# A change to a kernel

A Trainium2 kernel in Tile for eight cores. Each change is traced through the code before it is run; then its result is given, and at the end why.

## The kernel

This version passes the check below.

~~~python
import numpy as np
import ml_dtypes
import concourse.bass as bass
import concourse.tile as tile
from concourse import mybir
F32 = mybir.dt.float32
BF = mybir.dt.bfloat16
ET = mybir.EngineType
MAN = {ET.PE, ET.DVE, ET.Activation, ET.SP}
U32 = mybir.dt.uint32
ALU = mybir.AluOpType
ACT = mybir.ActivationFunctionType
AX = mybir.AxisListType
NB = 16
GB = 8
NG = 2
W = 46
S = 47
K = 16
C = 64
D = 128
L = 750
TW = GB * W
TS = GB * S
NJ = 16
STARTS = [max(0, 48 * j - 8) for j in range(15)] + [L - 64]
HB = GB // 2
HW = HB * W
P4 = TS // 4
def input_shard_spec():
    return {"x": (("core_a", "core_b", "hbm"), None, None)}
def _consts():
    bf = ml_dtypes.bfloat16
    ident = np.eye(128, dtype=np.float32)
    cen = ident - 1.0 / 128
    ones = np.ones((128, 1), np.float32) / 128
    msk = np.zeros((128, 8), np.float32)
    for b in range(8):
        msk[b * 16:(b + 1) * 16, b] = 1
    iota = np.tile(np.arange(8, dtype=np.float32)[None], (128, 1))
    perm = np.zeros((128, 48), np.float32)
    for kp in range(16):
        k = 2 * (kp % 8) + kp // 8
        perm[2 * k + 1, kp] = 1
        perm[2 * k, 32 + kp] = 1
    c = np.concatenate([ident, cen, ones, ones, msk, iota, perm], axis=1).astype(bf)
    sel = np.zeros((66, 16, 64), np.float32)
    p = np.arange(64)
    for kp in range(16):
        par, kk = kp // 8, kp % 8
        k = 2 * kk + par
        sel[kp, kp] = 1
        sel[32 + kp, kp] = 1
        sel[64, kp] = 1
        sel[65, kp] = k - p
    base = np.zeros((2, GB, W), np.float32)
    for w in range(W):
        base[0, :, w] = 16 * w - STARTS[w // 3]
    base[1] = 1
    pos = np.arange(S, dtype=np.float32)[:, None]
    div = np.exp(np.arange(0, D, 2, dtype=np.float32) * np.float32(-np.log(10000.0) / D))
    pe = np.zeros((S, D), np.float32)
    pe[:, 0::2] = np.sin(pos * div)
    pe[:, 1::2] = np.cos(pos * div)
    return c, sel.reshape(66, -1).astype(bf), base.reshape(2, -1).astype(bf), np.ascontiguousarray(pe.T)
def kernel(tc, ins, outs):
    nc = tc.nc
    x = ins["x"]
    out = outs[0]
    c_np, sel_np, base_np, pe_np = _consts()
    c_dr = nc.inline_tensor(c_np, "k_consts")
    sel_dr = nc.inline_tensor(sel_np, "k_sel")
    base_dr = nc.inline_tensor(base_np, "k_base")
    pe_dr = nc.inline_tensor(pe_np, "k_pe")
    with (
        tc.tile_pool(name="const", bufs=1) as cp,
        tc.tile_pool(name="work", bufs=2) as wp,
        tc.tile_pool(name="psA", bufs=4, space=bass.MemoryType.PSUM) as psA,
        tc.tile_pool(name="psB", bufs=4, space=bass.MemoryType.PSUM) as psB,
        tc.tile_pool(name="dram", bufs=2, space=bass.MemoryType.DRAM) as dp,
    ):
        pools = (psA, psB)
        def ps(shape, dt=F32, g=1):
            return pools[g].tile(shape, dt, tag="g", name="psg")
        xw, xb, R = [], [], []
        for g in range(NG):
            xw.append(cp.tile([W, GB, K * C], BF, name=f"xw{g}"))
            xb.append(cp.tile([128, HB, NJ, C], BF, name=f"xb{g}"))
            R.append(cp.tile([66, TW], BF, name=f"R{g}"))
        def load_xw(g):
            for h in range(2):
                b0 = g * GB + h * HB
                nc.sync.dma_start(
                    xw[g][:, h * HB:(h + 1) * HB, :],
                    x[b0:b0 + HB, 0:W * K, :].rearrange("b (w k) c -> w b (k c)", k=K))
        def load_xb(g):
            x0 = x[0:1, 0:1, :]
            for b in range(HB):
                for h in range(2):
                    bb = g * GB + h * HB + b
                    nc.sync.dma_start(
                        xb[g][h * 64:(h + 1) * 64, b, 1:15, :],
                        bass.AP(x0.tensor, bb * L * C + STARTS[1] * C, [[C, 64], [48 * C, 14], [1, C]]))
            for j in (0, 15):
                for h in range(2):
                    b0 = g * GB + h * HB
                    (nc.scalar if g == 0 else nc.sync).dma_start(
                        xb[g][h * 64:(h + 1) * 64, :, j, :],
                        x[b0:b0 + HB, STARTS[j]:STARTS[j] + 64, :].rearrange("b p c -> p b c"))
        warm = cp.tile([128, 512], BF)
        nc.vector.memset(warm[:], 0.0)
        for i in range(9):
            pw = ps([128, 512])
            nc.tensor.matmul(pw[:], lhsT=warm[:, 0:128], rhs=warm[:], start=True, stop=True)
        def fill(ap, reps):
            sh = list(ap.shape)
            n = 1
            for v in sh[1:]:
                n *= v
            rhs = warm[:, 0:n]
            if len(sh) == 3:
                rhs = rhs.rearrange("p (a b) -> p a b", a=sh[1])
            for _ in range(reps):
                nc.tensor.matmul(ap, lhsT=warm[:, 0:sh[0]], rhs=rhs, start=True, stop=True)
        load_xw(0)
        cst = cp.tile([128, 322], BF)
        nc.scalar.dma_start(cst[:], c_dr[:, :])
        ident = cst[:, 0:128]
        cen = cst[:, 128:256]
        ones1 = cst[:, 256:257]
        msk8 = cst[:, 258:266]
        iota8 = cst[:, 266:274]
        perm = cst[0:32, 274:322]
        wo = cp.tile([32, C * K], BF)
        nc.scalar.dma_start(wo[:], ins["L0_tok_w_off"].rearrange("o c k -> o (c k)"))
        boffr = cp.tile([32, 1], BF)
        nc.gpsimd.dma_start(boffr[:], ins["L0_tok_b_off"].rearrange("(o f) -> o f", f=1))
        sel = cp.tile([66, 16, 64], BF)
        nc.scalar.dma_start(sel[:], sel_dr[:, :].rearrange("p (k l) -> p k l", k=16))
        for g in range(NG):
            nc.vector.memset(R[g][0:64, :], 0.0)
            nc.gpsimd.dma_start(R[g][64:66, :], base_dr[:, :])
        wot = cp.tile([128, 8, 128], BF)
        nc.vector.memset(wot[:], 0.0)
        load_xb(0)
        load_xw(1)
        wd = cp.tile([128, C * K], BF)
        nc.gpsimd.dma_start(wd[:], ins["L0_tok_w_def"].rearrange("o c k -> o (c k)"))
        wqkv = cp.tile([128, 3, 128], BF)
        for i, n in enumerate(("Wq", "Wk", "Wv")):
            nc.gpsimd.dma_start(wqkv[:, i, :], ins["L0_attn_" + n][:, :])
        w1a = cp.tile([16, 256], BF)
        nc.gpsimd.dma_start(w1a[:], ins["L0_attn_W1"][:, :])
        pe_t = cp.tile([128, S], F32)
        nc.gpsimd.dma_start(pe_t[:], pe_dr[:, :])
        misc = cp.tile([13, 128], BF)
        nc.gpsimd.dma_start(misc[0:8, :], ins["L0_ffn_b1"][:, :])
        nc.gpsimd.dma_start(misc[8:9, :], ins["L0_ffn_sb1"].rearrange("(o f) -> o f", o=1))
        nc.gpsimd.dma_start(misc[9:10, :], ins["L0_tok_b_def"].rearrange("(o f) -> o f", o=1))
        nc.gpsimd.dma_start(misc[10:11, :], ins["L0_tok_cls_token"].rearrange("a o f -> (a o) f"))
        nc.gpsimd.dma_start(
            misc[11:12, :].rearrange("o (b h) -> o b h", h=16),
            ins["L0_attn_b1"].rearrange("(o f) -> o f", o=1).unsqueeze(1).broadcast_to([1, 8, 16]))
        nc.gpsimd.dma_start(
            misc[12:13, :].rearrange("o (b h) -> o b h", h=16),
            ins["L0_attn_W2"][:, :].unsqueeze(1).broadcast_to([1, 8, 16]))
        gwr = cp.tile([8, 128], BF)
        nc.gpsimd.dma_start(gwr[:], ins["L0_ffn_gate_w"][:, :])
        b2a = cp.tile([128, 128], BF)
        nc.gpsimd.memset(b2a[:], 0.0)
        nc.gpsimd.dma_start(b2a[0:8, :], ins["L0_ffn_b2"][:, :])
        nc.gpsimd.dma_start(b2a[32:33, :], ins["L0_ffn_sb2"].rearrange("(o f) -> o f", o=1))
        mhalf = cp.tile([128, 4], F32)
        nc.gpsimd.memset(mhalf[:], -0.5)
        w1 = cp.tile([128, 9, 128], BF)
        w2 = cp.tile([128, 9, 128], BF)
        cts = []
        for g in range(NG):
            ct = cp.tile([128, TS], BF, name=f"ct{g}")
            nc.gpsimd.memset(ct[:], 0.0)
            nc.gpsimd.memset(ct[32:33, :], 1.0)
            cts.append(ct)
        def load_ffn():
            nc.sync.dma_start(w1[:, 0:8, :], ins["L0_ffn_w1"].rearrange("e h f -> h e f"))
            nc.sync.dma_start(w1[:, 8, :], ins["L0_ffn_sw1"][:, :])
            nc.sync.dma_start(w2[:, 0:8, :], ins["L0_ffn_w2"].rearrange("e h f -> h e f"))
            nc.sync.dma_start(w2[:, 8, :], ins["L0_ffn_sw2"][:, :])
        boff = cp.tile([48, 1], F32)
        pt = ps([48, 1])
        nc.tensor.matmul(pt[:], lhsT=perm, rhs=boffr[:], start=True, stop=True)
        nc.vector.tensor_copy(boff[:], pt[:])
        wor = cp.tile([32, 8, 128], BF)
        nc.vector.tensor_copy(
            wor[:].rearrange("o kk (par c) -> o kk par c", par=2),
            wo[:].rearrange("o (c kk par) -> o kk par c", par=2, c=C))
        pt = ps([128, 8, 32], BF)
        for kk in range(8):
            nc.tensor.transpose(pt[:, kk, :], wor[:, kk, :], ident[0:32, 0:32])
        ptv = pt[:].rearrange("p kk (k q t) -> p kk q k t", q=2, t=2)
        for t in range(2):
            o0 = 0 if t == 1 else 32
            nc.vector.tensor_copy(
                wot[:, :, o0:o0 + 16].rearrange("p kk (q k) -> p kk q k", q=2), ptv[:, :, :, :, t])
        st = [dict(), dict()]
        def s_xpose(g):
            d = st[g]
            xT = d["xT"] = wp.tile([128, GB, 8, W], BF, tag="xT", name="xT")
            for b2 in range(GB // 2):
                pt = ps([128, 2, 8, W], BF, g)
                for i in range(2):
                    for kk in range(8):
                        nc.tensor.transpose(
                            pt[:, i, kk, :], xw[g][:, b2 * 2 + i, kk * 128:(kk + 1) * 128], ident[0:W, 0:W])
                if b2 % 2 == 0:
                    nc.scalar.copy(xT[:, b2 * 2:b2 * 2 + 2], pt[:])
                else:
                    nc.vector.tensor_copy(xT[:, b2 * 2:b2 * 2 + 2], pt[:])
                yield
        def s_off(g):
            d = st[g]
            xT = d["xT"]
            po = ps([128, GB, W], F32, g)
            fill(po[:], 5 if g == 0 else 3)
            for kk in range(8):
                nc.tensor.matmul(po[:], lhsT=wot[:, kk, :], rhs=xT[:, :, kk, :], start=(kk == 0), stop=(kk == 7))
            pof = po[:].rearrange("p b w -> p (b w)")
            r = R[g]
            ady = wp.tile([48, TW], F32, tag="ady", name="ady")
            nc.scalar.activation(ady[32:48, :], pof[32:48, :], ACT.Abs, bias=boff[32:48, :])
            nc.vector.tensor_scalar(r[0:16, :], pof[0:16, :], boff[0:16, :], None, op0=ALU.add)
            wyn = wp.tile([48, TW], BF, tag="wyn", name="wyn")
            nc.vector.tensor_scalar(wyn[32:48, :], ady[32:48, :], 1.0, 1.0, op0=ALU.min, op1=ALU.subtract)
            nc.vector.scalar_tensor_tensor(
                r[32:48, :], in0=pof[0:16, :], scalar=boff[0:16, :], in1=r[0:16, :], op0=ALU.add, op1=ALU.subtract)
            wyd = dp.tile([16, TW], BF, tag="wyd", name="wyd")
            nc.sync.dma_start(wyd[:], wyn[32:48, :])
            wyb = d["wyb"] = wp.tile([128, 8, TW], BF, tag="wyb", name="wyb")
            for par in range(2):
                nc.sync.dma_start(
                    wyb[par * 64:(par + 1) * 64],
                    wyd[par * 8:par * 8 + 8, :].unsqueeze(0).broadcast_to([64, 8, TW]))
            yield
        def s_hat(g):
            d = st[g]
            r = R[g]
            H = d["H"] = wp.tile([128, 16, HW], BF, tag="H", name="H")
            for k2 in range(8):
                pd = ps([128, 2, HW], F32, g)
                if k2 == 0:
                    fill(pd[:], 6 if g == 0 else 1)
                for i in range(2):
                    for h in range(2):
                        nc.tensor.matmul(
                            pd[h * 64:(h + 1) * 64, i, :], lhsT=sel[:, k2 * 2 + i, :],
                            rhs=r[:, h * HW:(h + 1) * HW], start=True, stop=True)
                ab = wp.tile([128, 2, HW], BF, tag="ab", name="ab", bufs=4)
                nc.scalar.activation(ab[:], pd[:], ACT.Abs)
                nc.vector.tensor_scalar(
                    H[:, k2 * 2:k2 * 2 + 2, :], ab[:], 1.0, 1.0, op0=ALU.min, op1=ALU.subtract)
                yield
        def s_interp(g):
            d = st[g]
            H, wyb = d["H"], d["wyb"]
            val = d["val"] = wp.tile([128, GB, 8, W], BF, tag="val", name="val")
            for b in range(HB):
                pv = [ps([128, 8, W], F32, g) for _ in range(2)]
                for j in range(NJ):
                    w0 = 3 * j
                    n = min(3, W - w0)
                    for h in range(2):
                        for par in range(2):
                            nc.tensor.matmul(
                                pv[h][par * 64:(par + 1) * 64, :, w0:w0 + n], lhsT=xb[g][h * 64:(h + 1) * 64, b, j, :],
                                rhs=H[h * 64:(h + 1) * 64, par * 8:par * 8 + 8, b * W + w0:b * W + w0 + n],
                                start=True, stop=True)
                for h in range(2):
                    bb = h * HB + b
                    nc.vector.tensor_tensor(val[:, bb], pv[h][:], wyb[:, :, bb * W:(bb + 1) * W], op=ALU.mult)
                yield
        def s_conv(g):
            d = st[g]
            val = d["val"]
            pc = ps([128, GB, W], F32, g)
            fill(pc[:], 2)
            for kk in range(8):
                nc.tensor.matmul(pc[:], lhsT=wdt[:, kk, :], rhs=val[:, :, kk, :], start=(kk == 0), stop=(kk == 7))
            h = d["h"] = wp.tile([128, GB, S], BF, tag="h", name="h")
            nc.gpsimd.tensor_copy(h[:, :, 0:1], clsc[:].unsqueeze(1).broadcast_to([128, GB, 1]))
            nc.vector.tensor_tensor(
                h[:, :, 1:S], pc[:], posb[:, 1:S].unsqueeze(1).broadcast_to([128, GB, W]), op=ALU.add)
            yield
        def s_ln(g, key):
            d = st[g]
            hf = d[key][:].rearrange("p b s -> p (b s)")
            pc = ps([128, TS], F32, g)
            fill(pc[:], 2)
            nc.tensor.matmul(pc[:], lhsT=cen, rhs=hf, start=True, stop=True)
            sq = wp.tile([128, TS], BF, tag="sq", name="sq")
            nc.scalar.activation(sq[:], pc[:], ACT.Square)
            xc = wp.tile([128, TS], BF, tag="xc", name="xc")
            nc.scalar.copy(xc[:], pc[:])
            yield
            pb = ps([128, TS], F32, g)
            fill(pb[:], 2)
            pvr = ps([P4, 4], F32, g)
            for j in range(4):
                nc.tensor.matmul(pvr[:, j:j + 1], lhsT=sq[:, j * P4:(j + 1) * P4], rhs=ones1, start=True, stop=True)
            ve = wp.tile([P4, 4], F32, tag="ve", name="ve")
            nc.vector.tensor_scalar(ve[:], pvr[:], 1e-5, None, op0=ALU.add)
            rs = wp.tile([P4, 4], BF, tag="rs", name="rs")
            nc.gpsimd.tensor_tensor(rs[:], ve[:], mhalf[0:P4, :], op=ALU.pow)
            yield
            fill(pb[:], 3)
            for j in range(4):
                nc.tensor.matmul(
                    pb[:, j * P4:(j + 1) * P4], lhsT=rs[:, j:j + 1].broadcast_to([P4, 128]),
                    rhs=ident[0:P4, 0:P4], start=True, stop=True)
            xn = d["xn"] = wp.tile([128, TS], BF, tag="xn", name="xn")
            nc.vector.tensor_tensor(xn[:], pb[:], xc[:], op=ALU.mult)
            yield
        def s_pre(g):
            d = st[g]
            xn = d["xn"]
            phq = ps([128, 2, 64], F32, g)
            for i in range(2):
                for b in range(GB):
                    nc.tensor.matmul(
                        phq[:, i, 0:S], lhsT=ublk[i][:, b * 128:(b + 1) * 128],
                        rhs=xn[:, b * S:(b + 1) * S], start=(b == 0), stop=(b == GB - 1))
            hqk = wp.tile([128, 2, S], BF, tag="hqk", name="hqk")
            nc.vector.tensor_copy(hqk[:, 0, :], phq[:, 0, 0:S])
            nc.vector.tensor_scalar(hqk[:, 1, :], phq[:, 1, 0:S], mcol[:, 11:12], None, op0=ALU.add)
            yield
            pp = ps([128, TS], F32, g)
            nc.tensor.matmul(pp[:], lhsT=amat[:], rhs=xn[:], start=True, stop=True)
            pT = wp.tile([128, TS], BF, tag="pT", name="pT")
            nc.scalar.copy(pT[:], pp[:])
            yield
            hid = wp.tile([128, S, S], BF, tag="hid", name="hid")
            pS = d["pS"] = ps([S, S, GB], F32, g)
            def est(ka, kb):
                for k in range(ka, kb):
                    nc.tensor.matmul(
                        pS[:, k, :], lhsT=hid[:, k, :], rhs=w2blk[:], start=False, stop=True, skip_group_check=True)
            for ci, k0 in enumerate(range(0, S, 10)):
                n = min(10, S - k0)
                pp2 = ps([128, 10, S], F32, g)
                nc.tensor.matmul(
                    pp2[:, 0:n, :], lhsT=ident, rhs=hqk[:, 0:1, :].broadcast_to([128, n, S]), start=True, stop=False)
                nc.tensor.matmul(
                    pp2[:, 0:n, :], lhsT=ident, rhs=hqk[:, 1, k0:k0 + n].unsqueeze(2).broadcast_to([128, n, S]),
                    start=False, stop=True)
                nc.scalar.activation(hid[:, k0:k0 + n, :], pp2[:, 0:n, :], ACT.Tanh)
                if ci == 1:
                    for b in range(GB):
                        nc.tensor.matmul(
                            pS[:, :, b], lhsT=pT[:, b * S:(b + 1) * S], rhs=xn[:, b * S:(b + 1) * S], start=(b == 0),
                            stop=False, skip_group_check=True)
                yield
                if ci >= 2:
                    est(k0 - 20, k0 - 10)
            est(30, 40)
            vsb = d["vsb"] = wp.tile([S, GB, 128], BF, tag="vsb", name="vsb")
            for q in range(2):
                pvv = ps([S, 4, 128], F32, g)
                for i in range(4):
                    b = q * 4 + i
                    nc.tensor.matmul(pvv[:, i, :], lhsT=xn[:, b * S:(b + 1) * S], rhs=wvt[:], start=True, stop=True)
                if q == 0:
                    est(40, 47)
                nc.scalar.copy(vsb[:, q * 4:q * 4 + 4, :], pvv[:])
            yield
        def s_soft(g):
            d = st[g]
            pS, vsb, h = d["pS"], d["vsb"], d["h"]
            pSv = pS[:].rearrange("q k b -> q b k")
            mx = wp.tile([S, GB], BF, tag="mx", name="mx")
            nc.vector.tensor_reduce(mx[:], pSv, axis=AX.X, op=ALU.max, negate=True)
            nc.tensor.matmul(
                pS[:], lhsT=ident[0:S, 0:S], rhs=mx[:].unsqueeze(1).broadcast_to([S, S, GB]), start=False, stop=True,
                skip_group_check=True)
            sd = wp.tile([S, GB, S], BF, tag="sd", name="sd")
            nc.scalar.activation(sd[:], pSv, ACT.Exp)
            yield
            sm = wp.tile([S, GB], F32, tag="sm", name="sm")
            nc.vector.tensor_reduce(sm[:], sd[:], axis=AX.X, op=ALU.add)
            rc = wp.tile([S, GB], F32, tag="rc", name="rc")
            nc.vector.reciprocal(rc[:], sm[:])
            at = wp.tile([S, GB, S], BF, tag="at", name="at")
            nc.vector.tensor_tensor(at[:], sd[:], rc[:].unsqueeze(2).broadcast_to([S, GB, S]), op=ALU.mult)
            yield
            pT2 = ps([S, GB, 64], BF, g)
            for b in range(GB):
                nc.tensor.transpose(pT2[:, b, 0:S], at[:, b, :], ident[0:S, 0:S])
            att = wp.tile([S, GB, S], BF, tag="att", name="att")
            nc.vector.tensor_copy(att[:], pT2[:, :, 0:S])
            yield
            pav = ps([128, GB, S], F32, g)
            for b in range(GB):
                nc.tensor.matmul(pav[:, b, :], lhsT=vsb[:, b, :], rhs=att[:, b, :], start=True, stop=True)
            h2 = d["h2"] = wp.tile([128, GB, S], BF, tag="h2", name="h2")
            nc.vector.tensor_tensor(h2[:], pav[:], h[:], op=ALU.add)
            yield
        def s_gate(g):
            d = st[g]
            xn = d["xn"]
            ct = cts[g]
            xnv = xn[:].rearrange("p (t j) -> p j t", j=4)
            pg = ps([P4, 4, 8], F32, g)
            for j in range(4):
                nc.tensor.matmul(pg[:, j, :], lhsT=xnv[:, j, :], rhs=gwt[:], start=True, stop=True)
            lg = wp.tile([P4, 4, 8], F32, tag="lg", name="lg")
            nc.vector.tensor_copy(lg[:], pg[:])
            yield
            m8 = wp.tile([P4, 4, 8], F32, tag="m8", name="m8")
            i8 = wp.tile([P4, 4, 8], U32, tag="i8", name="i8")
            for j in range(4):
                nc.vector.max(m8[:, j, :], lg[:, j, :])
            dl = wp.tile([P4, 4, 8], F32, tag="dl", name="dl")
            nc.vector.tensor_tensor(dl[:], lg[:], m8[:, :, 0:1].broadcast_to([P4, 4, 8]), op=ALU.subtract)
            ex = wp.tile([P4, 4, 8], F32, tag="ex", name="ex")
            nc.scalar.activation(ex[:], dl[:], ACT.Exp)
            for j in range(4):
                nc.vector.max_index(i8[:, j, :], m8[:, j, :], lg[:, j, :])
            yield
            if8 = wp.tile([P4, 4, 2], F32, tag="if8", name="if8")
            nc.vector.tensor_copy(if8[:], i8[:, :, 0:2])
            mk = wp.tile([P4, 4, 2, 8], F32, tag="mk", name="mk")
            nc.vector.tensor_tensor(
                mk[:], iota8[0:P4].unsqueeze(1).unsqueeze(1).broadcast_to([P4, 4, 2, 8]),
                if8[:].unsqueeze(3).broadcast_to([P4, 4, 2, 8]), op=ALU.is_equal)
            mks = wp.tile([P4, 4, 8], F32, tag="mks", name="mks")
            nc.vector.tensor_tensor(mks[:], mk[:, :, 0, :], mk[:, :, 1, :], op=ALU.add)
            yield
            em = wp.tile([P4, 4, 8], F32, tag="em", name="em")
            nc.vector.tensor_tensor(em[:], ex[:], mks[:], op=ALU.mult)
            sm = wp.tile([P4, 4], F32, tag="gsm", name="gsm")
            nc.vector.tensor_reduce(sm[:], em[:], axis=AX.X, op=ALU.add)
            nc.vector.tensor_scalar(sm[:], sm[:], 1e-20, None, op0=ALU.add)
            rc = wp.tile([P4, 4], F32, tag="grc", name="grc")
            nc.vector.reciprocal(rc[:], sm[:])
            cb = wp.tile([P4, 4, 8], BF, tag="cb", name="cb")
            nc.vector.tensor_tensor(cb[:], em[:], rc[:].unsqueeze(2).broadcast_to([P4, 4, 8]), op=ALU.mult)
            yield
            pct = ps([8, 4, 128], BF, g)
            for j in range(4):
                nc.tensor.transpose(pct[:, j, 0:P4], cb[:, j, :], ident[0:P4, 0:P4])
            nc.vector.tensor_copy(ct[0:8, :].rearrange("e (t j) -> e j t", j=4), pct[:, :, 0:P4])
            yield
        def s_moe(g):
            d = st[g]
            xn, h2 = d["xn"], d["h2"]
            ct = cts[g]
            h1 = wp.tile([128, 9, TS], BF, tag="h1", name="h1")
            py = ps([P4, 4, 128], F32, g)
            order = (8, 0, 1, 2, 3, 4, 5, 6, 7)
            def yacc(lv, rhs, start=False, stop=False):
                v = lv.rearrange("p (t j) -> p j t", j=4)
                for j in range(4):
                    nc.tensor.matmul(
                        py[:, j, :], lhsT=v[:, j, :], rhs=rhs, start=start and j == 0, stop=stop,
                        skip_group_check=True)
            done = []
            for e in order:
                pz = ps([128, TS], F32, g)
                nc.tensor.matmul(pz[:], lhsT=w1[:, e, :], rhs=xn[:], start=True, stop=True)
                nc.scalar.activation(h1[:, e, :], pz[:], ACT.Relu, bias=mcol[:, e:e + 1])
                if e < 8:
                    pcb = ps([128, TS], F32, 0)
                    nc.tensor.matmul(
                        pcb[:], lhsT=ident[:, e:e + 1].broadcast_to([128, 128]), rhs=ct[:], start=True, stop=True)
                    cbe = pcb[:]
                    nc.vector.tensor_tensor(h1[:, e, :], h1[:, e, :], cbe, op=ALU.mult)
                if e == 8:
                    yacc(h2[:].rearrange("p b s -> p (b s)"), ident, start=True)
                    yacc(ct[:], b2a[:])
                done.append(e)
                if len(done) > 2:
                    yacc(h1[:, done[-3], :], w2[:, done[-3], :])
                yield
            tail = done[-2:]
            for e in tail:
                yacc(h1[:, e, :], w2[:, e, :], stop=(e == 7))
                yield
            o = d["o"] = wp.tile([P4, 4, 128], BF, tag="o", name="o")
            nc.vector.tensor_copy(o[:, 0:2], py[:, 0:2])
            nc.scalar.copy(o[:, 2:4], py[:, 2:4])
            yield
        outv = out.rearrange("(r g b) s d -> g r (b s d)", r=8, g=NG)
        def s_send(g):
            o = st[g]["o"]
            every = cp.tile([P4, 8, 512], BF, name=f"every{g}")
            with tc.collective(replica_groups=[list(range(8))], shared_outs=[every[:]], sems=1) as cc:
                (recv,) = cc.sems
                inc = cc.remote_dma_broadcast_einops(
                    every[:], o[:].rearrange("p j d -> p (j d)"), remote_sem=recv, repeat="R p f -> S p R f")
                cc.wait_inc(recv, inc, acquire=[every[:]])
            nc.sync.dma_start(outv[g].rearrange("r (p f) -> p r f", p=P4), every[:])
            yield
        def chain(*gens):
            for gen in gens:
                yield from gen
        def run(gen):
            for _ in gen:
                pass
        def mix(*gens):
            live = list(gens)
            while live:
                for q in list(live):
                    if next(q, live) is live:
                        live.remove(q)
        with tc.manual_schedule(engines=MAN):
            run(s_xpose(0))
            wdt = cp.tile([128, 8, 128], BF)
            wdr = cp.tile([128, 8, 128], BF)
            nc.vector.tensor_copy(
                wdr[:].rearrange("o kk (par c) -> o kk par c", par=2),
                wd[:].rearrange("o (c kk par) -> o kk par c", par=2, c=C))
            run(s_off(0))
            run(s_hat(0))
            pt = ps([128, 8, 128], BF)
            for kk in range(8):
                nc.tensor.transpose(pt[:, kk, :], wdr[:, kk, :], ident)
            nc.vector.tensor_copy(wdt[:], pt[:])
            pt = ps([128, 13], BF)
            nc.tensor.transpose(pt[:], misc[:], ident[0:13, 0:13])
            mcol = cp.tile([128, 13], F32)
            nc.vector.tensor_copy(mcol[:], pt[:])
            posb = cp.tile([128, S], F32)
            nc.vector.tensor_scalar(posb[:], pe_t[:], mcol[:, 9:10], None, op0=ALU.add)
            clsc = cp.tile([128, 1], F32)
            nc.vector.tensor_scalar(clsc[:], pe_t[:, 0:1], mcol[:, 10:11], None, op0=ALU.add)
            w2blk = cp.tile([128, 8], BF)
            nc.vector.tensor_scalar(w2blk[:], msk8, mcol[:, 12:13], None, op0=ALU.mult)
            pa = ps([128, 128])
            nc.tensor.matmul(pa[:], lhsT=wqkv[:, 0, :], rhs=wqkv[:, 1, :], start=True, stop=True)
            amat = cp.tile([128, 128], BF)
            nc.scalar.activation(amat[:], pa[:], ACT.Copy, scale=float(D) ** -0.5)
            pt = ps([128, 128], BF)
            nc.tensor.transpose(pt[:], wqkv[:, 2, :], ident)
            wvt = cp.tile([128, 128], BF)
            nc.vector.tensor_copy(wvt[:], pt[:])
            pt = ps([128, 2, 16], BF)
            for i in range(2):
                nc.tensor.transpose(pt[:, i, :], w1a[:, i * 128:(i + 1) * 128], ident[0:16, 0:16])
            w1t = cp.tile([128, 2, 16], BF)
            nc.vector.tensor_copy(w1t[:], pt[:])
            ublk = []
            for i in range(2):
                pu = ps([128, 16])
                nc.tensor.matmul(pu[:], lhsT=wqkv[:, i, :], rhs=w1t[:, i, :], start=True, stop=True)
                ub = cp.tile([128, 8 * 144], BF, name=f"ublk{i}")
                nc.vector.memset(ub[:], 0.0)
                nc.vector.tensor_copy(
                    ub[:].rearrange("p (b f) -> p b f", f=144)[:, :, 0:16],
                    pu[:].unsqueeze(1).broadcast_to([128, 8, 16]))
                ublk.append(ub)
            pt = ps([128, 8], BF)
            nc.tensor.transpose(pt[:], gwr[:], ident[0:8, 0:8])
            gwt = cp.tile([128, 8], BF)
            nc.vector.tensor_copy(gwt[:], pt[:])
            run(s_xpose(1))
            load_xb(1)
            run(s_off(1))
            load_ffn()
            mix(s_interp(0), s_hat(1))
            run(s_conv(0))
            mix(s_ln(0, "h"), s_interp(1))
            run(s_conv(1))
            mix(s_pre(0), s_ln(1, "h"))
            mix(chain(s_soft(0), s_ln(0, "h2")), s_pre(1))
            mix(chain(s_gate(0)), chain(s_soft(1)))
            mix(chain(s_moe(0)), chain(s_ln(1, "h2"), s_gate(1)))
            run(s_send(0))
            run(s_moe(1))
            run(s_send(1))
~~~

## The check

Each version is built for the chip and then run in the instruction-level simulator with its race detector on. The run must end, and the outputs must be finite and agree with the reference within bounds. A version can fail by a data race, a semaphore race, a deadlock, NaN or inf, wrong values, a read of memory that it has not written, or a refusal by the build. The simulator fills memory that was never written with NaN and refuses most reads of bytes that still belong to an earlier tile. Tile gives a tile its slot at its first write; tiles of one tag take their slots in the order in which the code first writes them, while other ready work may be reordered; a deadlock over slots is found when the kernel is built. The race detector takes semaphore waits and drains, with what follows from them, as order. Queue order serves between TensorE's matmuls and transposes, except in the row-tile case below; on another engine it does not order a compute instruction's write after an earlier compute instruction's read, whatever the distance. It also counts as data races, when nothing orders them, two engines on one PSUM bank and 32-partition quadrant, reads included; two matmuls from different row tiles of one tiling mode into one bank and quadrant; and two Pool instructions in which different Q7 cores both read or both write the same 16 partitions, the cores being counted from each operand's start partition. A wait on an engine's compute instruction covers its earlier compute instructions. Most reads of SBUF or PSUM bytes last written under another tensor's name are refused, padding included.

## Change 1, to the kernel above

~~~diff
--- before.py
+++ after.py
@@ -43,7 +43,6 @@
         k = 2 * (kp % 8) + kp // 8
         perm[2 * k + 1, kp] = 1
         perm[2 * k, 32 + kp] = 1
-    c = np.concatenate([ident, cen, ones, ones, msk, iota, perm], axis=1).astype(bf)
     sel = np.zeros((66, 16, 64), np.float32)
     p = np.arange(64)
     for kp in range(16):
@@ -62,16 +61,18 @@
     pe = np.zeros((S, D), np.float32)
     pe[:, 0::2] = np.sin(pos * div)
     pe[:, 1::2] = np.cos(pos * div)
-    return c, sel.reshape(66, -1).astype(bf), base.reshape(2, -1).astype(bf), np.ascontiguousarray(pe.T)
+    c = np.concatenate([ident, cen, ones, ones, msk, iota, perm], axis=1).astype(bf)
+    pet = np.ascontiguousarray(pe.T).astype(np.float32).view(bf)
+    c = np.concatenate([c, pet], axis=1)
+    return c, sel.reshape(66, -1).astype(bf), np.concatenate([base.reshape(2, -1)] * 2, axis=1).astype(bf)
 def kernel(tc, ins, outs):
     nc = tc.nc
     x = ins["x"]
     out = outs[0]
-    c_np, sel_np, base_np, pe_np = _consts()
+    c_np, sel_np, base_np = _consts()
     c_dr = nc.inline_tensor(c_np, "k_consts")
     sel_dr = nc.inline_tensor(sel_np, "k_sel")
     base_dr = nc.inline_tensor(base_np, "k_base")
-    pe_dr = nc.inline_tensor(pe_np, "k_pe")
     with (
         tc.tile_pool(name="const", bufs=1) as cp,
         tc.tile_pool(name="work", bufs=2) as wp,
@@ -82,11 +83,12 @@
         pools = (psA, psB)
         def ps(shape, dt=F32, g=1):
             return pools[g].tile(shape, dt, tag="g", name="psg")
-        xw, xb, R = [], [], []
+        xw, xb = [], []
+        Rt = cp.tile([66, NG, TW], BF, name="Rt")
+        R = [Rt[:, 0, :], Rt[:, 1, :]]
         for g in range(NG):
             xw.append(cp.tile([W, GB, K * C], BF, name=f"xw{g}"))
             xb.append(cp.tile([128, HB, NJ, C], BF, name=f"xb{g}"))
-            R.append(cp.tile([66, TW], BF, name=f"R{g}"))
         def load_xw(g):
             for h in range(2):
                 b0 = g * GB + h * HB
@@ -104,7 +106,7 @@
             for j in (0, 15):
                 for h in range(2):
                     b0 = g * GB + h * HB
-                    (nc.scalar if g == 0 else nc.sync).dma_start(
+                    nc.sync.dma_start(
                         xb[g][h * 64:(h + 1) * 64, :, j, :],
                         x[b0:b0 + HB, STARTS[j]:STARTS[j] + 64, :].rearrange("b p c -> p b c"))
         warm = cp.tile([128, 512], BF)
@@ -123,7 +125,7 @@
             for _ in range(reps):
                 nc.tensor.matmul(ap, lhsT=warm[:, 0:sh[0]], rhs=rhs, start=True, stop=True)
         load_xw(0)
-        cst = cp.tile([128, 322], BF)
+        cst = cp.tile([128, 322 + 2 * S], BF)
         nc.scalar.dma_start(cst[:], c_dr[:, :])
         ident = cst[:, 0:128]
         cen = cst[:, 128:256]
@@ -131,28 +133,25 @@
         msk8 = cst[:, 258:266]
         iota8 = cst[:, 266:274]
         perm = cst[0:32, 274:322]
+        pe_t = cst[:, 322:322 + 2 * S].bitcast(F32)
         wo = cp.tile([32, C * K], BF)
         nc.scalar.dma_start(wo[:], ins["L0_tok_w_off"].rearrange("o c k -> o (c k)"))
         boffr = cp.tile([32, 1], BF)
         nc.gpsimd.dma_start(boffr[:], ins["L0_tok_b_off"].rearrange("(o f) -> o f", f=1))
         sel = cp.tile([66, 16, 64], BF)
         nc.scalar.dma_start(sel[:], sel_dr[:, :].rearrange("p (k l) -> p k l", k=16))
-        for g in range(NG):
-            nc.vector.memset(R[g][0:64, :], 0.0)
-            nc.gpsimd.dma_start(R[g][64:66, :], base_dr[:, :])
+        nc.vector.memset(Rt[0:64], 0.0)
+        nc.gpsimd.dma_start(Rt[64:66], base_dr[:, :].rearrange("p (g n) -> p g n", g=NG))
         wot = cp.tile([128, 8, 128], BF)
         nc.vector.memset(wot[:], 0.0)
-        load_xb(0)
-        load_xw(1)
         wd = cp.tile([128, C * K], BF)
-        nc.gpsimd.dma_start(wd[:], ins["L0_tok_w_def"].rearrange("o c k -> o (c k)"))
+        nc.scalar.dma_start(wd[:], ins["L0_tok_w_def"].rearrange("o c k -> o (c k)"))
         wqkv = cp.tile([128, 3, 128], BF)
         for i, n in enumerate(("Wq", "Wk", "Wv")):
-            nc.gpsimd.dma_start(wqkv[:, i, :], ins["L0_attn_" + n][:, :])
+            nc.scalar.dma_start(wqkv[:, i, :], ins["L0_attn_" + n][:, :])
+        load_xb(0)
         w1a = cp.tile([16, 256], BF)
         nc.gpsimd.dma_start(w1a[:], ins["L0_attn_W1"][:, :])
-        pe_t = cp.tile([128, S], F32)
-        nc.gpsimd.dma_start(pe_t[:], pe_dr[:, :])
         misc = cp.tile([13, 128], BF)
         nc.gpsimd.dma_start(misc[0:8, :], ins["L0_ffn_b1"][:, :])
         nc.gpsimd.dma_start(misc[8:9, :], ins["L0_ffn_sb1"].rearrange("(o f) -> o f", o=1))
@@ -172,6 +171,11 @@
         nc.gpsimd.dma_start(b2a[32:33, :], ins["L0_ffn_sb2"].rearrange("(o f) -> o f", o=1))
         mhalf = cp.tile([128, 4], F32)
         nc.gpsimd.memset(mhalf[:], -0.5)
+        ublk = []
+        for i in range(2):
+            ub = cp.tile([128, 8 * 144], BF, name=f"ublk{i}")
+            nc.vector.memset(ub[:], 0.0)
+            ublk.append(ub)
         w1 = cp.tile([128, 9, 128], BF)
         w2 = cp.tile([128, 9, 128], BF)
         cts = []
@@ -234,6 +238,8 @@
                 r[32:48, :], in0=pof[0:16, :], scalar=boff[0:16, :], in1=r[0:16, :], op0=ALU.add, op1=ALU.subtract)
             wyd = dp.tile([16, TW], BF, tag="wyd", name="wyd")
             nc.sync.dma_start(wyd[:], wyn[32:48, :])
+            if g == 0:
+                load_xw(1)
             wyb = d["wyb"] = wp.tile([128, 8, TW], BF, tag="wyb", name="wyb")
             for par in range(2):
                 nc.sync.dma_start(
@@ -342,15 +348,24 @@
                 for k in range(ka, kb):
                     nc.tensor.matmul(
                         pS[:, k, :], lhsT=hid[:, k, :], rhs=w2blk[:], start=False, stop=True, skip_group_check=True)
+            pre = wp.tile([128, 17, S], BF, tag="pre", name="pre")
+            for kk in ((30, 40), (40, 47)):
+                n = kk[1] - kk[0]
+                nc.gpsimd.tensor_tensor(
+                    pre[:, kk[0] - 30:kk[1] - 30, :], hqk[:, 0:1, :].broadcast_to([128, n, S]),
+                    hqk[:, 1, kk[0]:kk[1]].unsqueeze(2).broadcast_to([128, n, S]), op=ALU.add)
             for ci, k0 in enumerate(range(0, S, 10)):
                 n = min(10, S - k0)
-                pp2 = ps([128, 10, S], F32, g)
-                nc.tensor.matmul(
-                    pp2[:, 0:n, :], lhsT=ident, rhs=hqk[:, 0:1, :].broadcast_to([128, n, S]), start=True, stop=False)
-                nc.tensor.matmul(
-                    pp2[:, 0:n, :], lhsT=ident, rhs=hqk[:, 1, k0:k0 + n].unsqueeze(2).broadcast_to([128, n, S]),
-                    start=False, stop=True)
-                nc.scalar.activation(hid[:, k0:k0 + n, :], pp2[:, 0:n, :], ACT.Tanh)
+                if k0 < 30:
+                    pp2 = ps([128, 10, S], F32, g)
+                    nc.tensor.matmul(
+                        pp2[:, 0:n, :], lhsT=ident, rhs=hqk[:, 0:1, :].broadcast_to([128, n, S]), start=True, stop=False)
+                    nc.tensor.matmul(
+                        pp2[:, 0:n, :], lhsT=ident, rhs=hqk[:, 1, k0:k0 + n].unsqueeze(2).broadcast_to([128, n, S]),
+                        start=False, stop=True)
+                    nc.scalar.activation(hid[:, k0:k0 + n, :], pp2[:, 0:n, :], ACT.Tanh)
+                else:
+                    nc.scalar.activation(hid[:, k0:k0 + n, :], pre[:, k0 - 30:k0 - 30 + n, :], ACT.Tanh)
                 if ci == 1:
                     for b in range(GB):
                         nc.tensor.matmul(
@@ -423,12 +438,11 @@
             for j in range(4):
                 nc.vector.max_index(i8[:, j, :], m8[:, j, :], lg[:, j, :])
             yield
-            if8 = wp.tile([P4, 4, 2], F32, tag="if8", name="if8")
-            nc.vector.tensor_copy(if8[:], i8[:, :, 0:2])
+            if8 = i8[:, :, 0:2]
             mk = wp.tile([P4, 4, 2, 8], F32, tag="mk", name="mk")
             nc.vector.tensor_tensor(
                 mk[:], iota8[0:P4].unsqueeze(1).unsqueeze(1).broadcast_to([P4, 4, 2, 8]),
-                if8[:].unsqueeze(3).broadcast_to([P4, 4, 2, 8]), op=ALU.is_equal)
+                if8.unsqueeze(3).broadcast_to([P4, 4, 2, 8]), op=ALU.is_equal)
             mks = wp.tile([P4, 4, 8], F32, tag="mks", name="mks")
             nc.vector.tensor_tensor(mks[:], mk[:, :, 0, :], mk[:, :, 1, :], op=ALU.add)
             yield
@@ -437,55 +451,81 @@
             sm = wp.tile([P4, 4], F32, tag="gsm", name="gsm")
             nc.vector.tensor_reduce(sm[:], em[:], axis=AX.X, op=ALU.add)
             nc.vector.tensor_scalar(sm[:], sm[:], 1e-20, None, op0=ALU.add)
-            rc = wp.tile([P4, 4], F32, tag="grc", name="grc")
-            nc.vector.reciprocal(rc[:], sm[:])
             cb = wp.tile([P4, 4, 8], BF, tag="cb", name="cb")
-            nc.vector.tensor_tensor(cb[:], em[:], rc[:].unsqueeze(2).broadcast_to([P4, 4, 8]), op=ALU.mult)
+            nc.vector.tensor_tensor(cb[:], em[:], sm[:].unsqueeze(2).broadcast_to([P4, 4, 8]), op=ALU.divide)
             yield
             pct = ps([8, 4, 128], BF, g)
             for j in range(4):
                 nc.tensor.transpose(pct[:, j, 0:P4], cb[:, j, :], ident[0:P4, 0:P4])
             nc.vector.tensor_copy(ct[0:8, :].rearrange("e (t j) -> e j t", j=4), pct[:, :, 0:P4])
             yield
-        def s_moe(g):
-            d = st[g]
-            xn, h2 = d["xn"], d["h2"]
+        def yacc(d, lv, rhs, start=False, stop=False):
+            v = lv.rearrange("p (t j) -> p j t", j=4)
+            for j in range(4):
+                nc.tensor.matmul(
+                    d["py"][:, j, :], lhsT=v[:, j, :], rhs=rhs, start=start and j == 0, stop=stop,
+                    skip_group_check=True)
+        def s_moez(g, e, h1):
+            pz = ps([128, TS], F32, g)
+            nc.tensor.matmul(pz[:], lhsT=w1[:, e, :], rhs=st[g]["xn"][:], start=True, stop=True)
+            nc.scalar.activation(h1[:, e, :], pz[:], ACT.Relu, bias=mcol[:, e:e + 1])
+        def s_out(g):
+            d = st[g]
+            py = d["py"]
+            o = d["o"] = wp.tile([P4, 4, 128], BF, tag="o", name="o")
+            nc.vector.tensor_copy(o[:, 0:2], py[:, 0:2])
+            nc.scalar.copy(o[:, 2:4], py[:, 2:4])
+            yield
+        ORDER = (8, 0, 1, 2, 3, 4, 5, 6, 7)
+        def s_moe_bc(g):
+            d = st[g]
+            ct = cts[g]
+            cd = dp.tile([8, TS], BF, tag="cd", name="cd")
+            cB = d["cB"] = wp.tile([128, 8, TS], BF, tag="cB", name="cB", bufs=1)
+            nc.sync.dma_start(cd[:], ct[0:8, :])
+            nc.sync.dma_start(cB[:], cd[:].unsqueeze(0).broadcast_to([128, 8, TS]))
+            yield
+        def s_moe1(g):
+            d = st[g]
+            h1 = d["h1"] = wp.tile([128, 9, TS], BF, tag="h1", name="h1")
+            for e in ORDER:
+                s_moez(g, e, h1)
+                yield
+        def s_moe2(g):
+            d = st[g]
+            h1, cB = d["h1"], d["cB"]
+            d["py"] = ps([P4, 4, 128], F32, g)
+            yacc(d, d["h2"][:].rearrange("p b s -> p (b s)"), ident, start=True)
+            yacc(d, cts[g][:], b2a[:])
+            yacc(d, h1[:, 8, :], w2[:, 8, :])
+            yield
+            for e in range(8):
+                nc.vector.tensor_tensor(h1[:, e, :], h1[:, e, :], cB[:, e, :], op=ALU.mult)
+                yacc(d, h1[:, e, :], w2[:, e, :], stop=(e == 7))
+                yield
+        def s_moe_t(g):
+            d = st[g]
             ct = cts[g]
             h1 = wp.tile([128, 9, TS], BF, tag="h1", name="h1")
-            py = ps([P4, 4, 128], F32, g)
-            order = (8, 0, 1, 2, 3, 4, 5, 6, 7)
-            def yacc(lv, rhs, start=False, stop=False):
-                v = lv.rearrange("p (t j) -> p j t", j=4)
-                for j in range(4):
-                    nc.tensor.matmul(
-                        py[:, j, :], lhsT=v[:, j, :], rhs=rhs, start=start and j == 0, stop=stop,
-                        skip_group_check=True)
+            d["py"] = ps([P4, 4, 128], F32, g)
             done = []
-            for e in order:
-                pz = ps([128, TS], F32, g)
-                nc.tensor.matmul(pz[:], lhsT=w1[:, e, :], rhs=xn[:], start=True, stop=True)
-                nc.scalar.activation(h1[:, e, :], pz[:], ACT.Relu, bias=mcol[:, e:e + 1])
+            for e in ORDER:
+                s_moez(g, e, h1)
                 if e < 8:
                     pcb = ps([128, TS], F32, 0)
                     nc.tensor.matmul(
                         pcb[:], lhsT=ident[:, e:e + 1].broadcast_to([128, 128]), rhs=ct[:], start=True, stop=True)
-                    cbe = pcb[:]
-                    nc.vector.tensor_tensor(h1[:, e, :], h1[:, e, :], cbe, op=ALU.mult)
+                    nc.vector.tensor_tensor(h1[:, e, :], h1[:, e, :], pcb[:], op=ALU.mult)
                 if e == 8:
-                    yacc(h2[:].rearrange("p b s -> p (b s)"), ident, start=True)
-                    yacc(ct[:], b2a[:])
+                    yacc(d, d["h2"][:].rearrange("p b s -> p (b s)"), ident, start=True)
+                    yacc(d, ct[:], b2a[:])
                 done.append(e)
                 if len(done) > 2:
-                    yacc(h1[:, done[-3], :], w2[:, done[-3], :])
-                yield
-            tail = done[-2:]
-            for e in tail:
-                yacc(h1[:, e, :], w2[:, e, :], stop=(e == 7))
-                yield
-            o = d["o"] = wp.tile([P4, 4, 128], BF, tag="o", name="o")
-            nc.vector.tensor_copy(o[:, 0:2], py[:, 0:2])
-            nc.scalar.copy(o[:, 2:4], py[:, 2:4])
-            yield
+                    yacc(d, h1[:, done[-3], :], w2[:, done[-3], :])
+                yield
+            for e in done[-2:]:
+                yacc(d, h1[:, e, :], w2[:, e, :], stop=(e == 7))
+                yield
         outv = out.rearrange("(r g b) s d -> g r (b s d)", r=8, g=NG)
         def s_send(g):
             o = st[g]["o"]
@@ -527,7 +567,7 @@
             mcol = cp.tile([128, 13], F32)
             nc.vector.tensor_copy(mcol[:], pt[:])
             posb = cp.tile([128, S], F32)
-            nc.vector.tensor_scalar(posb[:], pe_t[:], mcol[:, 9:10], None, op0=ALU.add)
+            nc.vector.tensor_scalar(posb[:], pe_t, mcol[:, 9:10], None, op0=ALU.add)
             clsc = cp.tile([128, 1], F32)
             nc.vector.tensor_scalar(clsc[:], pe_t[:, 0:1], mcol[:, 10:11], None, op0=ALU.add)
             w2blk = cp.tile([128, 8], BF)
@@ -545,16 +585,12 @@
                 nc.tensor.transpose(pt[:, i, :], w1a[:, i * 128:(i + 1) * 128], ident[0:16, 0:16])
             w1t = cp.tile([128, 2, 16], BF)
             nc.vector.tensor_copy(w1t[:], pt[:])
-            ublk = []
             for i in range(2):
                 pu = ps([128, 16])
                 nc.tensor.matmul(pu[:], lhsT=wqkv[:, i, :], rhs=w1t[:, i, :], start=True, stop=True)
-                ub = cp.tile([128, 8 * 144], BF, name=f"ublk{i}")
-                nc.vector.memset(ub[:], 0.0)
                 nc.vector.tensor_copy(
-                    ub[:].rearrange("p (b f) -> p b f", f=144)[:, :, 0:16],
+                    ublk[i][:].rearrange("p (b f) -> p b f", f=144)[:, :, 0:16],
                     pu[:].unsqueeze(1).broadcast_to([128, 8, 16]))
-                ublk.append(ub)
             pt = ps([128, 8], BF)
             nc.tensor.transpose(pt[:], gwr[:], ident[0:8, 0:8])
             gwt = cp.tile([128, 8], BF)
@@ -566,11 +602,14 @@
             mix(s_interp(0), s_hat(1))
             run(s_conv(0))
             mix(s_ln(0, "h"), s_interp(1))
-            run(s_conv(1))
-            mix(s_pre(0), s_ln(1, "h"))
+            mix(s_pre(0), chain(s_conv(1), s_ln(1, "h")))
             mix(chain(s_soft(0), s_ln(0, "h2")), s_pre(1))
-            mix(chain(s_gate(0)), chain(s_soft(1)))
-            mix(chain(s_moe(0)), chain(s_ln(1, "h2"), s_gate(1)))
+            mix(s_gate(0), s_soft(1))
+            run(s_moe_bc(0))
+            mix(s_moe1(0), s_ln(1, "h2"))
+            mix(s_moe2(0), s_gate(1))
+            run(s_out(0))
             run(s_send(0))
-            run(s_moe(1))
+            run(s_moe_t(1))
+            run(s_out(1))
             run(s_send(1))
~~~

### Trace

1. The hunks, in order.
   - `_consts`: `pe` becomes 94 bf16 columns on the end of `c`; `base` is doubled along the columns.
   - `Rt [66, NG, TW]` replaces two R tiles, and `R[g]` becomes a view of it.
   - `load_xb`: all DMAs go on SP.
   - `cst` is widened to 416 columns; `pe_t` is a bitcast view of it.
   - One memset and one DMA fill `Rt`. `wd` and `wqkv` move to the ACT queue. `load_xw(1)` moves into `s_off(0)`.
   - The `ublk` memsets move ahead of the manual schedule.
   - `s_pre`: new tag `pre`, two Pool adds, and k0 of 30 and 40 bypass PSUM.
   - `s_gate`: `if8` becomes a view of the U32 `i8`; reciprocal and multiply become a divide.
   - `s_moe` is split: group 0 uses a DRAM tile `cd` and a broadcast `cB`; group 1 keeps the old form.
   - The final sequence is remixed.

2. Constants. The old width is 128+128+1+1+8+8+48 = 322. `pe.T` is [128, 47] fp32, so its bf16 view is [128, 94], giving 416 = 322 + 2·47. Does the fp32 view start on an element boundary? Column 322 is byte 644 = 4·161, and the row is 832 bytes, also a multiple of 4. The Trainium skill's SBUF page asks for a start at a multiple of the accessed element size, which holds. The readers are `posb` and `clsc` on VectorE; TensorE reads only columns below 322. Half-words that look like bf16 NaN may exist, but the only engine reading them reads whole fp32 words; a DMA copies bytes. A small doubt stays over a finiteness check on the copy itself, and no printed line settles it.

3. `Rt`. `Rt[0:64]` zeroes both groups, and rows 64 and 65 come from a [2, 736] array seen as [2, 2, 368]. Is any row read by `rhs=r[:, ...]` unwritten? Rows 16:32 and 48:64 come from the memset, 0:16 and 32:48 from `s_off`, 64:66 from the DMA. All 66 are written under the one name. `s_off(1)` writes columns of group 1 while `s_hat(0)` reads group 0: disjoint bytes.

4. DMA queues. HWDGE cannot cast. Are `wd` and `wqkv` casts? The passing code sends `x`, `L0_tok_w_off` and `ffn_w1` to BF tiles from SP or ACT, so those inputs arrive as bf16. The declared dtype of `L0_tok_w_def` and `Wq` is not printed; nothing marks them as different. `xb` slots 0 and 15 plus 1:15 cover all 16. `xw[1]` is loaded in `s_off(0)`, before `s_xpose(1)` reads it; its DMAs depend on nothing, so the `wyb` loads behind them on SP cannot be stuck.

5. `pre`. The Pool adds write 0:10 and 10:17. ACT reads `pre[:, 0:10]` at k0=30 and `pre[:, 10:17]` at k0=40 with n=7. Operands are SBUF bf16 broadcasts starting at partition 0, legal for GpSimd, and each Q7 core keeps its own 16 partitions. `hqk` is written by VectorE earlier in the code; Tile's semaphores order both edges. For `est`: ci=2 gives 0–10, ci=3 gives 10–20, ci=4 gives 20–30, then 30–40 and 40–47, every `hid` block having been written by then. Rounding the sum to bf16 before Tanh is a relative error of about 2^-8 at most, comparable with rounding `hid`. It closes.

6. `s_gate`. Does the new `i8` operand fit its pattern? It is (8,4), (1,2), (0,8): three free dims, while `if8` collapsed to two. The scalar-operand page gives `tensor_tensor` three 3-D patterns, and the SBUF page puts partitions in a separate channel count, so three dims fit. U32 values 0–7 become exact fp32. `max_index` writes all eight slots. The divide has `sm` + 1e-20 below it, and the top entry of `em` is 1, so no zero divisor. VectorE has a divide ALU operation.

7. The MoE of group 0. `cd` takes ct[0:8] after the transposed copy in `s_gate(0)`; `cB` reads `cd`, with the same dependence form as `wyd` to `wyb`. All 128 partitions by 8 by 376 are filled. In `s_moe1`, e=8, 0, …, 7 write every `h1` slice. In `s_moe2`, `py` starts with one `start=True` at j=0; j=1..3 find cleared bits in that bank and overwrite, and all later products add. Terms are h2, the biases through ct row 32 and rows 0:8, expert 8, then experts 0–7 each scaled by `cB[:, e]`, with stop at 7. That is the former sum with none doubled. Group 1's `s_moe_t` is the old code with `d["py"]`.

8. PSUM slots, four per pool. During `s_pre(0)`, psA holds `pS` and rotates `phq`, `pp`, `pp2`, `pvv` through three. `s_conv(1)` and `s_ln(1)` use psB, where `s_interp(1)` has finished. In `s_moe1(0)` only `pz` rotates; `py` is first written after the last `pz`, each freed by its Relu. In `s_moe_t(1)`, `py` and `pz` are in psB, `pcb` in psA. No tile waits on a later instruction.

9. SBUF slots. `xn` with two buffers is written in the order ln(0,h), ln(1,h), ln(0,h2), ln(1,h2). The third takes the slot of the first after `s_pre(0)` has ended; the fourth after `s_pre(1)`. `h1` has two uses and `cB` one. Tile covers the reuse.

10. Space, in bytes padded to 32. Const: xw 32768, xb 16384, `every` 16384, `ublk` 4608, w1 and w2 4608, seven 2048-byte tiles 14336, and the rest 7936: 97024. Work: 50176 for one set of the double-buffered tags, including `pre` 1600 and h1 6784, so 100352; `ab` 2944; `cB` 6016. The sum is 206336 against about 208 KiB. It fits with about 6,500 over.

11. Remix. `s_conv(1)` now follows the first trip of `s_pre(0)`; it needs `val(1)`, `clsc` and `posb`, all finished earlier. `s_out(0)` precedes `s_send(0)`. `ublk` is zeroed on all columns before the 16-column writes at stride 144, so the last lhsT, columns 896:1024, is written.

12. No fault was followed to a failure. The riskiest new access is the fp32 view in `cst`, closed by byte 644 being a multiple of 4 and the DMA covering all 416 columns; next is the U32 operand of `is_equal`, closed by the three-dimension pattern. What remains is builder acceptance of mixed dtypes and of the divide. The forecast is a pass.

Verdict before the run: it passes the check (chance of passing: 77 in 100).

### Result

The version produced NaN or inf.

~~~text
concourse.bass_interp.WorkerFailure: Worker process crashed during simulation: 1 (exit code 1), 3 (exit code 1), 4 (exit code 1), 6 (exit code 1), 7 (exit code 1), 8 (exit code 1)
Worker 1 raised bass_rust.NonfiniteError: k_consts has 244 nan elements, 0.4582331730769231%
(The other workers' errors are in this exception's `raised`, and on stderr.)
~~~

## Trying a fix

Step 2 raised this doubt: the fp32 `pet`, viewed as bf16, puts NaN-like half-words into `k_consts`, and 244 of its 128 × 416 elements, 0.458%, are NaN. The repair tried here declares the same bytes as fp32 words: finite, since each bf16 pair takes its exponent from a finite half.

~~~diff
--- before.py
+++ after.py
@@ -64,5 +64,5 @@
     c = np.concatenate([ident, cen, ones, ones, msk, iota, perm], axis=1).astype(bf)
     pet = np.ascontiguousarray(pe.T).astype(np.float32).view(bf)
-    c = np.concatenate([c, pet], axis=1)
+    c = np.concatenate([c, pet], axis=1).view(np.float32)
     return c, sel.reshape(66, -1).astype(bf), np.concatenate([base.reshape(2, -1)] * 2, axis=1).astype(bf)
 def kernel(tc, ins, outs):
@@ -127,5 +127,5 @@
         load_xw(0)
         cst = cp.tile([128, 322 + 2 * S], BF)
-        nc.scalar.dma_start(cst[:], c_dr[:, :])
+        nc.scalar.dma_start(cst[:].bitcast(F32), c_dr[:, :])
         ident = cst[:, 0:128]
         cen = cst[:, 128:256]
~~~

Both DMA sides become [128, 208] fp32, so the ACT queue casts nothing and every byte lands where it did. The first 161 words pair finite bf16 values and the last 47 are `pe`, so all are finite. The bitcast has the form already used for `pe_t`; SBUF space is unchanged. What remains is a fault of the later hunks that the first failure hid, such as the divide or the U32 operand. Chance of passing: 84 in 100.

The patched version stopped with an error in the simulator.

~~~text
concourse.bass_interp.WorkerFailure: Worker process crashed during simulation: 1 (exit code 1), 2 (exit code 1), 3 (exit code 1), 4 (exit code 1), 5 (exit code 1), 6 (exit code 1), 7 (exit code 1), 8 (exit code 1)
Worker 1 raised NotImplementedError: DVE TensorTensor wait:S[DVE_88]>=100 out=[dt.bfloat16@cb_1576_set:[[32, 94], [1, 32]]] in=[dt.float32@em_1571_set:[[32, 94], [1, 32]], dt.float32@gsm_1573_set:[[4, 94], [1, 4], [0, 8]]] op=AluOpType.divide  update:S[DVE_88]++1 layer=timed_kernel: divide has no VectorE implementation on trn2 (neuron-cc rejects it); use GpSimd
(The other workers' errors are in this exception's `raised`, and on stderr.)
~~~

### A second try, on top of the first

The first fault is gone: the message no longer names `k_consts`, and the run has reached `s_gate`. Another fault that it hid now shows. Worker 1 refuses a DVE TensorTensor with in `em` and `gsm`, out `cb` and `op=AluOpType.divide`: VectorE has no such operation on trn2. That is the line of change 1 which replaced the reciprocal and the multiply; step 6 took the divide for granted. The U32 operand of `is_equal` feeds `mk`, `mks` and so `em`, which is already computed. The repair has to form `em / sm` from operations that VectorE has. The reciprocal and multiply are chosen because `s_soft` uses both and the kernel passed with them here. No other printed line divides on an engine.

~~~diff
--- before.py
+++ after.py
@@ -453,5 +453,7 @@
             nc.vector.tensor_scalar(sm[:], sm[:], 1e-20, None, op0=ALU.add)
             cb = wp.tile([P4, 4, 8], BF, tag="cb", name="cb")
-            nc.vector.tensor_tensor(cb[:], em[:], sm[:].unsqueeze(2).broadcast_to([P4, 4, 8]), op=ALU.divide)
+            rc = wp.tile([P4, 4], F32, tag="grc", name="grc")
+            nc.vector.reciprocal(rc[:], sm[:])
+            nc.vector.tensor_tensor(cb[:], em[:], rc[:].unsqueeze(2).broadcast_to([P4, 4, 8]), op=ALU.mult)
             yield
             pct = ps([8, 4, 128], BF, g)
~~~

The restored pair reads `sm`, at least 1 for each token, and writes `cb` as the passing kernel did. Tag `grc` costs two padded slots of 32 bytes against the about 6,500 bytes left by step 10. The rest of the change stays. Execution has passed the constants, the `is_equal` and the first gate's sum; still unproven are the DRAM broadcast through `cd` and `cB`, the split sums of group 0 and the final race report. Chance of passing: 88 in 100.

The patched version passed the check.

The passing run confirms both repairs in the simulator, not on a chip. The first only satisfies the check: the same constant bytes are moved, now under a dtype in which they are finite. The second removes a real fault: a reciprocal and a multiply replace an operation that VectorE lacks. Only the single-instruction divide of the change is given up. A divide on GpSimd stayed untried. No run tested the `cd` and `cB` broadcast or the `pre` adds alone.

## Why change 1 failed

The deciding rule for the constants is the simulator's: it tests the source that a `dma_start` reads, in the dtype of the view through which it is read, and the DMA reads `c_dr[:, :]` without a bitcast, so as bf16. A low half-word of an fp32 value is arbitrary mantissa bits, and it reads as bf16 NaN where its exponent field is all ones with a nonzero fraction. The cosine for `pe[4, 127]` is about 1 − 1.07e-7, which fp32 rounds to 0x3F7FFFFE; its low half 0xFFFE is such a NaN. Before the change `pe_np` was inlined as fp32 under a name of its own.

The rule for the second fault is the message's: on trn2 VectorE has no elementwise divide. The Trainium skill's VectorE page names divide ALU operations only as what `Reciprocal` runs inside, and the unchanged kernel used just that, followed by a multiply.

On a chip the view of the constants would do no harm by itself: the DMA copies bytes without a cast, `pe_t` is read as aligned fp32, and the bf16 slices stop at column 322. The divide is different, since the compiler rejects it. The failing version was not run on a chip.

The trace in hindsight. Step 2 saw that "Half-words that look like bf16 NaN may exist", then left "A small doubt stays over a finiteness check on the copy itself, and no printed line settles it". It rested its case on what the engines read.

The check as stated asks for finite outputs, and it also lists "NaN or inf" among the ways in which a version fails, without limiting that to the outputs. The printed code fixes the data: evaluating one entry, `np.cos(pos * div)` at position 4 in the last column, turns "may exist" into "do exist".

Step 12 named this view as the riskiest access but closed it by byte 644 and DMA coverage, which concern alignment and unwritten memory, not finiteness.

Step 6 went wrong with "VectorE has a divide ALU operation": an ALU stage used inside `Reciprocal` does not give `tensor_tensor` a divide. Step 12 still listed the divide as open, and that doubt deserved more weight, because no line of the passing kernel uses it. The patched version keeps the U32 operand of `is_equal`, so that other doubt of step 12 was unfounded for this check.

To carry over. When a change packs fp32 data into a bf16 tensor by a bit view, evaluate all the half-words as bf16, since a few samples can miss the NaNs, and ask whether any instruction or DMA, the load included, reads them through a bf16 view. Correct fp32 reads later do not answer that. And when a change brings in an operation that the passing kernel never uses on that engine, do not infer support from the engine's internal ALU stages.
